# A change to a kernel

A Trainium2 kernel in raw Bass. Each change is traced through the code before it is run; then its result is given, and at the end why.

## The inputs

From the reference program:

~~~python
kernel_name = 'mk_gnn_resnorm_d4_gnn_r8_548fa7'
~~~

The reference program's inputs, by name, type and shape:

~~~text
x: float32 [6250, 128]
src: int32 [106250]
dst: int32 [106250]
edge_type_4: int32 [106250]
L0_gnn_W_proj: float32 [128, 128]
L0_gnn_a_src: float32 [1, 4, 32]
L0_gnn_a_tgt: float32 [1, 4, 32]
L0_gnn_bias: float32 [128]
L1_gnn_W_msg: float32 [128, 128]
L1_gnn_W_self: float32 [128, 128]
L1_gnn_b_self: float32 [128]
L1_gnn_gamma: float32 [128]
L1_gnn_beta: float32 [128]
L2_gnn_w_i: float32 [128]
L2_gnn_w_j: float32 [128]
L3_gnn_weight: float32 [5, 128, 128]
L3_gnn_bias: float32 [5, 128]
~~~

## The kernel

This version passes the check below. Parts that the changes do not touch are left out, as marked.

~~~python
import numpy as np
from contextlib import ExitStack
import concourse.bass as bass
from concourse import mybir
FP = mybir.dt.float32
BF = mybir.dt.bfloat16
I32 = mybir.dt.int32
ALU = mybir.AluOpType
ACT = mybir.ActivationFunctionType
AXX = mybir.AxisListType.X
RMAX = bass.bass_isa.ReduceOp.max
ds = bass.ds
P = 128
N = 6250
E = 106250
D = 128
H = 4
DR = 1 + 3 * H
DH = D // H
R = 4
NB = -(-N // P)
NP = NB * P
LAST = N - (NB - 1) * P
U = 8
RING = 4
K = -(-E // (P * U * RING)) * U * RING
GROUPS = K // U
# ... lines 28 to 32 left out
TG = -(-K // P)
KP = TG * P
W = 96
GP = P // U
WIDE = NP + W
FAR = 32768
BIG_F = 3.38e38
# ... lines 40 to 46 left out
HALF = 4 * P
class Chain:
    def __init__(self, eng, sem, start=0):
        self.eng, self.sem, self.start, self.n = eng, sem, start, 0
    def step(self, ins):
        self.n += 1
        ins.then_inc(self.sem, 1)
        self.eng.wait_ge(self.sem, self.start + self.n)
class Node:
    def __init__(self, sem, name):
        self.sums_ready = sem(f"{name}_n_sums")
        self.turned = sem(f"{name}_n_turned")
        self.taken = sem(f"{name}_n_taken")
        self.x_in, self.x_used = sem(f"{name}_n_xin"), sem(f"{name}_n_xused")
        self.chain, self.part_chain = sem(f"{name}_n_chain"), sem(f"{name}_n_pchain")
        self.root_in, self.root_out = sem(f"{name}_n_rin"), sem(f"{name}_n_rout")
        self.inverted, self.scaled = sem(f"{name}_n_inv"), sem(f"{name}_n_scaled")
        self.rows_ready, self.stored = sem(f"{name}_n_rows"), sem(f"{name}_n_stored")
        self.rows_turned, self.copied = sem(f"{name}_n_rturned"), sem(f"{name}_n_copied")
        self.multiplied, self.kept = sem(f"{name}_n_mult"), sem(f"{name}_n_kept")
        self.parts, self.parts_out = sem(f"{name}_n_parts"), sem(f"{name}_n_pout")
def per(ap, n):
    return ap.unsqueeze(len(ap.shape)).to_broadcast([*ap.shape, n])
def times(ap, n):
    return ap.unsqueeze(1).to_broadcast([ap.shape[0], n, *ap.shape[1:]])
def build(nc, x, xT, src, dst, etype, w_proj, a_src, a_tgt, bias0, w_msgT, w_selfT, b_self,
# ... lines 73 to 75 left out
    with ctx:
        def sb(name, shape, dt=FP):
            return ctx.enter_context(nc.sbuf_tensor(name, shape, dt))
        def sem(name):
            return nc.alloc_semaphore(name=name)
# ... lines 81 to 87 left out
        T0W = dram("target_terms0", (NP + W, 3 * H), BF)
# ... lines 89 to 93 left out
        T0 = dram("table0", (NP, D + H))
# ... lines 95 to 102 left out
        XBUF = sb("XBUF", [P, WIDE])
        X = XBUF[:, 0:NP].rearrange("p (b f) -> p b f", f=D)
        BIG = sb("BIG", [P, H * WIDE])
# ... lines 106 to 120 left out
        RELROW = sb("RELROW", [P, KP])
# ... lines 122 to 141 left out
        IDENT = sb("IDENT", [P, P])
# ... lines 143 to 147 left out
        SC = sb("SC", [P, 16])
# ... lines 149 to 158 left out
        ZERO = sb("ZERO", [P, P])
        G = sb("G", [P, RING, U, D + H])
# ... lines 161 to 168 left out
        GW = sb("GW", [P, 2, U, D])
        GF = G[:].rearrange("p r u f -> p (r u f)")
        SA, SX, YS, SD = (GF[:, i * 2 * HALF:(i + 1) * 2 * HALF].rearrange("p (q n) -> p q n", q=2) for i in range(4))
        SD = SD[0:DR]
        GWF = GW[:].rearrange("p q u f -> p (q u f)")
        YW = GWF[:, 0:8 * (D + H)].rearrange("p (u f) -> p u f", f=D + H)
        WS = GWF[:, 8 * (D + H):8 * (D + H) + 5 * D]
        WB = PROD[:]
        ROWT, PENT = PROD[:, 0:KP], PROD[:, KP:2 * KP]
        ST = sb("ST", [P, NB, 2 * H])
        BN6 = sb("BN6", [P, 2, 4, 6])
        SM = sb("SM", [P, 2, 4, 8])
        PS = [ctx.enter_context(nc.psum_tensor(f"PS{i}", [P, 512], FP)) for i in range(8)]
# ... lines 182 to 188 left out
        def half(turn, b):
            return turn * 2 + b, 4 - b, turn * 7 + 4 * b, turn * 7 * P + HALF * b
        def passes(eng):
# ... lines 192 to 198 stand in the diff
                              for i in range(5, 9))
            flat = lambda y: y.rearrange("p g e -> p (g e)")
            MK = BIG[:, 9 * KP:9 * KP + KP // 2].bitcast(BF).rearrange("p (g e) -> p g e", e=P)
            LB = BIG[:, 9 * KP + KP // 2:10 * KP].bitcast(BF).rearrange("p (g e) -> p g e", e=P)
            idx3 = BIG[:, 10 * KP:11 * KP].bitcast(I32)
            bmin = sb("bmin", [P, TG])
            gmin = sb("gmin", [TG, GP])
            gexp = sb("gexp", [TG, P])
            bm = sb("bm", [P, TG])
            order_i = sb("order_i", [TG, GP], I32)
            order = sb("order", [TG, GP])
# ... lines 210 to 213 left out
            iotas, red_in, red_out = sem("iotas"), sem("red_in"), sem("red_out")
            ident_ready, rows_ready, turned = sem("ident_ready"), sem("rows_ready"), sem("turned")
            base_ready, mask_ready, stored = sem("base_ready"), sem("mask_ready"), sem("stored")
# ... lines 217 to 223 stand in the diff
                    for to, of in ((DSTP[1:1 + E], dst), (SRCP[0:E], src), (TYPP[0:E], etype)):
                        sp.dma_start(to.rearrange("(a b) -> a b", b=850),
                                     of.rearrange("(a b) -> a b", b=850)).then_inc(padded, 16)
# ... lines 227 to 233 left out
                    for to, of in ((Rd, DSTP[1:]), (Rp, DSTP[0:KP * P]), (Rs, SRCP), (Rt, TYPP)):
                        sp.dma_start(to, lay(of)).then_inc(rows_in, 16)
                    sp.wait_ge(base_ready, 1)
                    sp.dma_start(BASED.rearrange("(g i) -> g i", i=GP), gmin[:]).then_inc(stored, 16)
# ... lines 238 to 241 left out
                    sp.wait_ge(mask_ready, 1)
                    sp.dma_start(MASKD.rearrange("(g p e) -> p g e", p=P, e=P), MK[:]).then_inc(stored, 16)
                    sp.wait_ge(idx3_ready, 1)
                    sp.dma_start(IDX3D, idx3).then_inc(stored, 16)
                    sp.wait_ge(base_in, 16)
# ... lines 247 to 264 stand in the diff
                    g.memset(neg[:], -1)
                    g.memset(zero, 0)
                    g.drain().then_inc(pads, 1)
# ... lines 268 to 271 left out
                    g.iota(PART[:], [[1, 1]], base=0, channel_multiplier=1,
                           allow_small_or_imprecise_dtypes=True)
                    g.iota(order_i[:], [[1, GP]], base=1, channel_multiplier=GP)
# ... lines 275 to 280 stand in the diff
                    v.memset(EPS[:], LN_EPS)
                    v.memset(ONE[:], 1.0)
                    v.memset(BASE[:], 0)
                    dve.wait_ge(iotas, 1)
                    v.tensor_scalar(IDENT[:], IOTA[:], ipart, None, ALU.is_equal).then_inc(ident_ready, 1)
# ... lines 286 to 288 left out
                    ch.step(v.tensor_scalar(order[:], order[:], float(2 * P), -4.0 * P, ALU.mult, ALU.add))
                    ch.step(v.tensor_scalar(order[:], order[:], float(2 * P * CHUNKS), None, ALU.min))
                    v.memset(XBUF[:, N:WIDE], 0.0)
                    v.memset(ZERO[:], 0.0).then_inc(zeroed, 1)
                    dve.wait_ge(x_in, 48)
# ... lines 294 to 311 stand in the diff
                    ch.step(v.tensor_reduce(SC[0:TG, 4:5], order[:], AXX, ALU.max))
# ... lines 313 to 332 stand in the diff
                            ins = v.tensor_copy(to[:, g0 * P:g1 * P], PS[2 * n + h][:, 0:(g1 - g0) * P])
                    ch.step(ins)
# ... lines 335 to 337 left out
                    dve.wait_ge(red_out, 1)
                    v.tensor_scalar(SC[:, 8:9], SC[:, 5:6], float(W), None, ALU.is_ge)
# ... lines 340 to 342 left out
                    ch.step(v.tensor_copy(FLAG[:, 0:2], SC[:, 5:7]))
                    ch.step(v.tensor_scalar(FLAG[:, 0:1], FLAG[:, 0:1], 5, None, ALU.logical_shift_right))
# ... lines 345 to 426 stand in the diff
                    v.tensor_reduce(SC[:, 14:15], ST[:, :, 0:H], XY, ALU.min)
# ... lines 428 to 435 stand in the diff
                    ch.step(v.tensor_tensor(SC[:, 1:2], SC[:, 1:2], SC[:, 0:1], ALU.add))
                    is_wide(ch, SC[:, 1:2], FLAG[:, 2:3])
                    ch.step(v.scalar_tensor_tensor(SHIFT0[:], SC[:, 0:1], SLOPE0, SC[:, 0:1], ALU.mult, ALU.max))
                    ch.step(v.tensor_scalar(NSHIFT0[:], SHIFT0[:], -1.0, None, ALU.mult))
                    ch.step(v.scalar_tensor_tensor(SC[:, 2:3], SC[:, 3:4], SLOPE0, SC[:, 3:4], ALU.mult, ALU.max))
                    ch.step(v.tensor_tensor(SC[:, 2:3], SHIFT0[:], SC[:, 2:3], ALU.subtract))
# ... lines 442 to 447 stand in the diff
            a.copy(IC[:], rows[:, 0:AHEAD]).then_inc(ready, RING)
        def next_indices(act, rows, pss, turn, b, rows_used, ready):
            k = act.snap(turn * AHEAD + (b * U + AHEAD), min_val=AHEAD, max_val=K + AHEAD - U)
            act.wait_ge(rows_used, number(pss, turn, b) + 1)
            a.copy(IC[:, b * U:(b + 1) * U], rows[:, ds(k, U)]).then_inc(ready, 1)
# ... lines 453 to 469 left out
        def place_windows(ch):
            v.tensor_scalar(BASE[:], BASE0[:], SHIFT[0:1, 0:1], float(NP), ALU.add, ALU.min)
            v.tensor_scalar(ROWT, RELROW[:], SHIFT[:, 0:1], -1.0, ALU.subtract, ALU.max)
            ch.step(v.tensor_scalar(REL[:], REL0[:], SHIFT[:, 0:1], None, ALU.subtract))
            v.tensor_scalar(ROWB[:], ROWT, 255.0, None, ALU.min)
            v.tensor_scalar(PEN[:], REL[:], 0.0, GONE, ALU.is_lt, ALU.mult)
            ch.step(v.tensor_scalar(PENT, REL[:], float(W), GONE, ALU.is_ge, ALU.mult))
            v.tensor_scalar(SHIFT[:], SHIFT[:], float(W), None, ALU.add)
            ch.step(v.tensor_tensor(PEN[:], PEN[:], PENT, ALU.add))
            pass_wait(ch.eng)
        def select(q, k):
            return v.tensor_tensor(SEL[:, q], times(IOTAP, U), per(REL[:, ds(k, U)], W), ALU.is_equal)
# ... lines 482 to 485 left out
        def window(eng, reg):
            return eng.snap(reg, min_val=0, max_val=NP)
        def add_window(dve, w, q, sum_chain, before, den_chain=None):
# ... lines 489 to 499 left out
        def load_turn(sp, reg, pss, turn, table, n, placed_rows, terms, row_in, win_in):
            for b in range(RING):
                at = sp.snap(turn * RING + (b + 1), min_val=1, max_val=GROUPS)
# ... lines 503 to 541 left out
        def start_acts(act, S):
            act.sem_inc(S.rows_ready, 1)
            act.sem_inc(S.copied, 1)
        def start_pe(pe, S):
            pe.sem_inc(S.turned, 1)
# ... lines 547 to 550 left out
        def copy_sums(act, S, n, blk, nb, with_den):
            act.wait_ge(S.turned, n + 1)
# ... lines 553 to 556 left out
        def turn_sums(pe, S, n, nb, with_den):
            pe.wait_ge(S.sums_ready, n + 1)
            pe.wait_ge(S.taken, n + 1)
            if not with_den:
                pe.wait_ge(S.kept, n + 1)
# ... lines 562 to 566 left out
            last.then_inc(S.turned, 1)
# ... lines 568 to 589 left out
        def write_rows(act, S, n, blk, nb, to, stored):
# ... lines 591 to 597 left out
            ins.then_inc(S.rows_ready, 1)
            act.wait_ge(S.rows_ready, n + 2)
            a.copy(to[:, ds(blk, nb), :], rows(NSX, nb))
        def turn_rows(pe, S, n, nb):
            pe.wait_ge(S.rows_ready, n + 2)
# ... lines 603 to 606 left out
        def copy_turned(act, S, n, nb):
            act.wait_ge(S.rows_turned, n + 2)
            act.wait_ge(S.multiplied, n + 1)
            a.copy(NST[:, 0:nb * P], PS[6][:, 0:nb * P]).then_inc(S.copied, 1)
        def load_x(sp, S, n, blk):
            sp.wait_ge(S.x_used, n + 1)
            pass_wait(sp)
            sp.dma_start(rows(XIN, 2), x[ds(blk * P, 2 * P), :].rearrange("(b p) f -> p b f", p=P)).then_inc(S.x_in, 16)
        def mix_neighbours(dve, S, n, blk, nb):
# ... lines 616 to 619 left out
            dve.wait_ge(S.turned, n + 2)
            v.tensor_copy(DEG[:, ds(blk, nb)], den[:, :, 0])
            dve.wait_ge(S.rows_ready, n + 1)
# ... lines 623 to 628 left out
            dve.wait_ge(S.x_in, n * 16 + 16)
# ... lines 630 to 634 left out
        def store_rows1(act, S, blk, nb):
            act.dma_start(T1.rearrange("(b p) f -> p b f", p=P)[:, ds(blk, nb), :], rows(NSX, nb)).then_inc(S.stored, 16)
        def self_term(pe, S, n, nb):
            pe.wait_ge(S.copied, n + 2)
            pe.wait_ge(S.kept, n + 1)
# ... lines 640 to 643 left out
        def keep_self(act, S, n, blk, nb):
            act.wait_ge(S.multiplied, n + 2)
            a.copy(HS[:, ds(blk, nb), :], rows(PS[7], nb)).then_inc(S.kept, 1)
        def messages(pe, S, n, nb):
# ... lines 648 to 651 left out
            last.then_inc(S.turned, 1)
# ... lines 653 to 684 left out
        def keep_scores(dve, S, n, blk, nb):
            ch = Chain(dve, S.part_chain, n * 5)
            both = PS[7][:, 0:2 * nb].rearrange("p (b f) -> p b f", f=2)
# ... lines 688 to 753 left out
                def _(dve):
                    with dve.If(is_general(dve)):
                        with dve.Fori(0, NODE_TURNS) as turn:
                            for b in range(2):
                                i, nb, blk, col = half(turn, b)
                                dve.wait_ge(stored[b], turn * 16 + 16)
                                v.tensor_tensor(YW[:, 4 * b:4 * b + nb, 0:D], XB[:, ds(blk, nb), :],
                                                per(RDEN[:, ds(blk, nb)], D), ALU.mult).then_inc(made, 1)
                    dve.nop()
# ... lines 763 to 769 left out
        def edges0():
            ic_ready, opened, sel_ready, pe_done = sem("e0_ic"), sem("e0_opened"), sem("e0_sel"), sem("e0_pe")
# ... lines 772 to 844 left out
                def _(pool):
                    gather_rows(pool, T0, D + H, ic_ready, opened, gathered, rows_used, 0)
# ... lines 847 to 980 left out
        def again0():
            red_in, red_out, guard_in, guard_out = sem("a0_red_in"), sem("a0_red_out"), sem("a0_gin"), sem("a0_gout")
# ... lines 983 to 986 left out
                def _(sp):
                    with sp.If(out_of_order(sp, 5)):
                        with sp.Fori(0, CHUNKS) as n:
                            load_x(sp, S, n, n * 2)
                        sp.wait_ge(S.x_in, 16 * CHUNKS)
                    sp.nop()
# ... lines 993 to 1011 left out
                def _(pool):
                    with pool.If(out_of_order(pool, 5)):
                        pool.wait_ge(red_in, 1)
                        g.partition_all_reduce(SC[:, 1:2], SC[:, 0:1], P, RMAX).then_inc(red_out, 1)
                    pool.nop()
                @block.tensor
                def _(pe):
                    with pe.If(out_of_order(pe, 5)):
                        start_pe(pe, S)
                        with pe.Fori(0, CHUNKS) as n:
                            turn_sums(pe, S, n, 2, True)
                            turn_rows(pe, S, n, 2)
                            self_term(pe, S, n, 2)
                    pe.nop()
# ... lines 1026 to 1042 left out
        def rest0():
# ... lines 1044 to 1049 left out
                def _(sp):
                    whole = NB - 1 - LEFT
                    sp.dma_start(XIN[0:LAST, whole * P:(whole + 1) * P], x[(NB - 1) * P:N]).then_inc(tail, 16)
                    sp.dma_start(rows(XIN, whole),
                                 x[LEFT * P:(NB - 1) * P].rearrange("(b p) f -> p b f", p=P)).then_inc(S.x_in, 16)
                    sp.wait_ge(tail, 16)
# ... lines 1056 to 1068 left out
                def _(pe):
                    start_pe(pe, S)
                    turn_sums(pe, S, 0, NB - LEFT, True)
                    pe.wait_ge(tri_ready, 1)
                    pe.wait_ge(deg_ready, 1)
                    t.matmul(PS[0][:, 0:NB], TRI, DEG[:], start=True, stop=True)
                    t.matmul(PS[1][:, 0:NB], ONE[:], DEG[:], start=True, stop=True).then_inc(counted, 1)
                    turn_rows(pe, S, 0, NB - LEFT)
                    self_term(pe, S, 0, NB - LEFT)
# ... lines 1078 to 1097 left out
        def edges1():
            ic_ready, opened, sel_ready, pe_done = sem("e1_ic"), sem("e1_opened"), sem("e1_sel"), sem("e1_pe")
# ... lines 1100 to 1152 left out
                def _(pool):
                    gather_rows(pool, T1, D, ic_ready, opened, gathered, pe_done, 2)
# ... lines 1155 to 1237 left out
        def again1():
# ... lines 1239 to 1241 left out
                def _(sp):
                    with sp.If(out_of_order(sp, 4)):
                        sp.sem_inc(S.stored, 16)
                        sp.sem_inc(S.parts_out, 16)
                        with sp.Fori(0, CHUNKS) as n:
                            store_rows2(sp, S, n, n * 2, 2)
                        sp.wait_ge(S.stored, 16 * CHUNKS + 16)
                        sp.wait_ge(S.parts_out, 16 * CHUNKS + 16)
                    sp.nop()
# ... lines 1251 to 1262 left out
                def _(pe):
                    with pe.If(out_of_order(pe, 4)):
                        start_pe(pe, S)
                        with pe.Fori(0, CHUNKS) as n:
                            messages(pe, S, n, 2)
                            turn_rows(pe, S, n, 2)
                            scores(pe, S, n, 2)
                    pe.nop()
                @block.vector
                def _(dve):
                    with dve.If(out_of_order(dve, 4)):
                        start_dve(dve, S)
                        dve.sem_inc(S.kept, 1)
                        with dve.Fori(0, CHUNKS) as n:
                            mix_messages(dve, S, n, n * 2, 2)
                            scales(dve, S, n * 2 + 2, n, 2)
                            keep_scores(dve, S, n, n * 2, 2)
                    dve.nop()
        def rest1():
            chain, red_in, red_out = sem("r1_chain"), sem("r1_redin"), sem("r1_redout")
# ... lines 1283 to 1286 left out
                def _(sp):
                    sp.sem_inc(S.stored, 16)
                    sp.sem_inc(S.parts_out, 16)
                    store_rows2(sp, S, 0, LEFT, nb)
                    sp.wait_ge(S.stored, 32)
                    sp.wait_ge(S.parts_out, 32)
                @block.scalar
                def _(act):
                    start_acts(act, S)
                    copy_sums(act, S, 0, LEFT, nb, False)
                    root(act, S, 1, nb)
                    root(act, S, 2, nb)
                    write_rows(act, S, 0, LEFT, nb, XB, True)
                    copy_turned(act, S, 0, nb)
                @block.tensor
                def _(pe):
                    start_pe(pe, S)
                    messages(pe, S, 0, nb)
                    turn_rows(pe, S, 0, nb)
                    scores(pe, S, 0, nb)
                @block.gpsimd
                def _(pool):
                    pool.wait_ge(red_in, 1)
                    g.partition_all_reduce(SC[:, 8:10], SC[:, 0:2], P, RMAX).then_inc(red_out, 1)
# ... lines 1311 to 1337 left out
        def exact0():
            arrived, read, chain, run_chain = sem("x0_arrived"), sem("x0_read"), sem("x0_chain"), sem("x0_run")
            ic_ready, gathered, turned, done = sem("x0_ic"), sem("x0_gathered"), sem("x0_turned"), sem("x0_done")
# ... lines 1341 to 1361 left out
                def _(act):
                    with act.If(act.value_load(FLAG[0:1, 2:3], min_val=0, max_val=1) > 0):
                        with act.Fori(0, K) as tile:
                            act.wait_ge(read, tile + 1)
                            a.copy(IC[:, 0:1], SRC[:, ds(tile, 1)]).then_inc(ic_ready, 1)
                    act.nop()
                @block.gpsimd
                def _(pool):
                    with pool.If(pool.value_load(FLAG[0:1, 2:3], min_val=0, max_val=1) > 0):
                        with pool.Fori(0, K) as tile:
                            pool.wait_ge(ic_ready, tile + 1)
                            pool.sem_inc(started, 1)
                            pool.indirect_dma_start(
                                out=G[:, 0, 0, :], out_offset=None, in_=T0,
                                in_offset=bass.IndirectOffsetOnAxis(ap=IC[:, 0:1], axis=0)).then_inc(gathered, 16)
                    pool.nop()
# ... lines 1378 to 1423 left out
        def exact2():
            arrived, read, chain, go = sem("x2_arrived"), sem("x2_read"), sem("x2_chain"), sem("x2_go")
            all_done, stored, back, shifts = sem("x2_all"), sem("x2_stored"), sem("x2_back"), sem("x2_shifts")
            ve, kept = sem("x2_ve"), sem("x2_kept")
# ... lines 1428 to 1490 left out
        def exact3():
            arrived, read, chain, go = sem("x3_arrived"), sem("x3_read"), sem("x3_chain"), sem("x3_go")
            ic_ready, gathered, turned, started = sem("x3_ic"), sem("x3_gathered"), sem("x3_turned"), sem("x3_started")
            col_ready, col_done, taken = sem("x3_col"), sem("x3_coldone"), sem("x3_taken")
            all_done, to_store, kept, listed = sem("x3_all"), sem("x3_to"), sem("x3_kept"), sem("x3_listed")
# ... lines 1496 to 1568 left out
        def edges2v_wide():
            ic_ready, opened, hot_ready, pe_done = sem("ev_ic"), sem("ev_opened"), sem("ev_hot"), sem("ev_pe")
# ... lines 1571 to 1578 left out
            with nc.Block() as block:
                @block.sync
                def _(sp):
                    with sp.If(sp.value_load(FLAG[0:1, 3:4], min_val=0, max_val=1) > 0):
                        reg = sp.alloc_register("ev_sp_base")
                        with sp.Fori(0, passes(sp)) as pss:
                            store_places(sp, placed, pss, row_out)
                            with sp.Fori(0, LAPS) as turn:
                                for b in range(RING):
# ... lines 1588 to 1590 left out
                                    at = group_of(sp, turn, b)
# ... lines 1592 to 1605 left out
                def _(pool):
                    with pool.If(pool.value_load(FLAG[0:1, 3:4], min_val=0, max_val=1) > 0):
                        gather_rows(pool, V2, 2, ic_ready, opened, gathered, rows_used, 0)
# ... lines 1609 to 1672 left out
        def edges2v_near():
# ... lines 1674 to 1687 left out
            at = 3 * WIDE
# ... lines 1689 to 1698 left out
            with nc.Block() as block:
                @block.sync
                def _(sp):
                    with sp.If(near(sp)):
                        reg = sp.alloc_register("en_sp_base")
                        sp.dma_start(LOB[:, 0, :], LOD[0:L].unsqueeze(0).to_broadcast([P, L])).then_inc(lo_in[0], 16)
                        with sp.Fori(0, passes(sp)) as pss:
                            store_places(sp, placed, pss, row_out)
                            with sp.Fori(0, LAPS) as turn:
                                for b in range(RING):
# ... lines 1709 to 1716 left out
                                    at = group_of(sp, turn, b)
# ... lines 1718 to 1853 left out
        def edges2():
            ic_ready, opened, sel_ready, pe_done = sem("e2_ic"), sem("e2_opened"), sem("e2_sel"), sem("e2_pe")
# ... lines 1856 to 1862 left out
                def _(sp):
                    with sp.If(is_general(sp)):
                        load_weights3(sp, w_in)
                        sp.wait_ge(w_in, 48)
                    sp.nop()
# ... lines 1868 to 1879 left out
                def _(pool):
                    with pool.If(is_general(pool)):
                        gather_rows(pool, T2, D, ic_ready, opened, gathered, pe_done, 2)
                    pool.nop()
# ... lines 1884 to 1938 left out
        def layer2():
# ... lines 1940 to 1949 left out
            own_ready, own_taken, sel_ready, pe_done = sem("y_own"), sem("y_taken"), sem("y_sel"), sem("y_pe")
# ... lines 1951 to 1957 left out
            C = D + 2
            PICK = PROD[:, U * C:U * C + U * NB].rearrange("p (u n) -> p u n", u=U)
            at = 3 * WIDE
# ... lines 1961 to 1967 left out
            at = U * C + U * NB
# ... lines 1969 to 1999 left out
            def sp_group(sp, turn, b):
                at = turn * RING + b
# ... lines 2002 to 2010 left out
            def sp_sums(sp, reg, first, end, keep0):
                with sp.Fori(first, end) as lap:
                    for h in range(2):
                        turn = lap * 2 + h
                        for b in range(RING):
# ... lines 2016 to 2023 left out
                            at = group_of(sp, turn, b)
# ... lines 2025 to 2135 left out
                def _(pool):
                    with pool.If(is_streamed(pool)):
                        gather_turns(pool, 0, PICKED // RING, T2, D)
                        gather_turns(pool, PICKED // RING, LAPS, T2C, C)
                    pool.nop()
# ... lines 2141 to 2342 left out
                def _(sp):
                    with sp.If(is_general(sp)):
                        sp.sem_inc(S.stored, 32)
                        with sp.Fori(0, CHUNKS) as n:
                            store_rows3(sp, S, n, n * 2, 2)
                        sp.wait_ge(S.stored, 32 * CHUNKS + 32)
                    sp.nop()
                @block.scalar
                def _(act):
                    with act.If(is_general(act)):
                        start_acts(act, S)
                        with act.Fori(0, CHUNKS) as n:
                            copy_sums(act, S, n, n * 2, 2, False)
                            root(act, S, n + 1, 2)
                            write_rows(act, S, n, n * 2, 2, X, False)
                            copy_turned(act, S, n, 2)
                    act.nop()
                @block.tensor
                def _(pe):
                    with pe.If(is_general(pe)):
                        start_pe(pe, S)
                        with pe.Fori(0, CHUNKS) as n:
                            turn_sums(pe, S, n, 2, False)
                            turn_rows(pe, S, n, 2)
                            relations(pe, S, n, 2)
                    pe.nop()
# ... lines 2369 to 2378 left out
        def rest2():
# ... lines 2380 to 2382 left out
            with nc.Block() as block:
                @block.sync
                def _(sp):
                    sp.dma_start(IDX3, IDX3D).then_inc(idx_in, 16)
                    sp.sem_inc(S.stored, 32)
                    store_rows3(sp, S, 0, LEFT, nb)
                    sp.wait_ge(S.stored, 32 + 16 * nb)
                    sp.wait_ge(idx_in, 16)
                @block.scalar
                def _(act):
                    start_acts(act, S)
                    copy_sums(act, S, 0, LEFT, nb, False)
                    root(act, S, 1, nb)
                    write_rows(act, S, 0, LEFT, nb, X, False)
                    copy_turned(act, S, 0, nb)
                @block.tensor
                def _(pe):
                    start_pe(pe, S)
                    turn_sums(pe, S, 0, nb, False)
                    turn_rows(pe, S, 0, nb)
                    relations(pe, S, 0, nb)
                @block.vector
                def _(dve):
                    start_dve(dve, S)
                    dve.sem_inc(S.kept, 1)
                    mix_weighted(dve, S, 0, LEFT, nb)
                    scales(dve, S, 1, 0, nb)
                    keep_relations(dve, S, 0, LEFT, nb)
        def edges3():
            ic_ready, turned, scanned = sem("e3_ic"), sem("e3_turned"), sem("e3_scanned")
# ... lines 2413 to 2421 left out
            with nc.Block() as block:
                @block.scalar
                def _(act):
                    first_indices(IDX3, ic_ready)
                    act.sem_inc(copied, 2)
                    with act.Fori(0, LAPS) as turn:
                        for b in range(RING):
                            i, q = turn * RING + b, 1 - b % 2
                            k = act.snap(turn * AHEAD + (b * U + AHEAD), min_val=AHEAD, max_val=K + AHEAD - U)
                            act.wait_ge(turned, i + 1)
                            a.copy(IC[:, b * U:(b + 1) * U], IDX3[:, ds(k, U)]).then_inc(ic_ready, 1)
# ... lines 2433 to 2435 left out
                            a.copy(RB[:, q, 4:8, :], PS[5 + 2 * q][:].rearrange("p (u f) -> p u f", u=4)).then_inc(copied, 1)
# ... lines 2437 to 2439 left out
                    a.copy(RB[:, 1, 4:8, :], PS[7][:].rearrange("p (u f) -> p u f", u=4)).then_inc(copied, 1)
                @block.gpsimd
                def _(pool):
                    with pool.Fori(0, LAPS) as turn:
                        for b in range(RING):
                            pool.wait_ge(ic_ready, turn * RING + b + 1)
                            pass_wait(pool)
                            gather_group(pool, T3, D, b, gathered)
# ... lines 2448 to 2471 left out
                def _(pe):
                    pe.sem_inc(back, 1)
                    with pe.Fori(0, LAPS) as turn:
                        for b in range(RING):
# ... lines 2476 to 2481 left out
                            last.then_inc(turned, 1)
# ... lines 2483 to 2489 left out
                def _(dve):
# ... lines 2491 to 2494 left out
                    with dve.Fori(0, LAPS) as turn:
                        for b in range(RING):
                            i, q = turn * RING + b, b % 2
                            dve.wait_ge(turned, i + 1)
# ... lines 2499 to 2508 left out
        def rows(ap, nb):
            return ap[:, 0:nb * P].rearrange("p (b f) -> p b f", f=D)
        def finish():
# ... lines 2512 to 2517 left out
            with nc.Block() as block:
                @block.gpsimd
                def _(pool):
                    for blk in range(NB):
                        pool.indirect_dma_start(out=AGG[:, blk, :], out_offset=None, in_=RUNS,
                                                in_offset=bass.IndirectOffsetOnAxis(ap=ENDI[:, blk:blk + 1], axis=0)
                                                ).then_inc(got[blk // 4], 16)
                def scale_part(dve, c, b0, b1):
                    dve.wait_ge(root_out, c + 1)
                    v.reciprocal(MO[:, b0:b1, 2], MO[:, b0:b1, 2]).then_inc(inverted, 1)
# ... lines 2528 to 2531 left out
                def _(dve):
                    ch = Chain(dve, chain)
                    for c, b0, b1 in parts:
                        A, Y = AGG[:, b0:b1, :], X[:, b0:b1, :]
                        dve.wait_ge(got[c], 16 * (b1 - b0))
# ... lines 2537 to 2539 left out
                        for blk in range(b0, b1):
                            ins = v.bn_stats(B6[:, blk, :], X[:, blk, :])
                        ch.step(ins)
                        for blk in range(b0, b1):
# ... lines 2544 to 2549 left out
                def _(act):
                    for c, b0, b1 in parts:
                        act.wait_ge(root_in, c + 1)
                        a.activation(MO[:, b0:b1, 2], MO[:, b0:b1, 5], ACT.Sqrt, bias=EPS[:]).then_inc(root_out, 1)
                        if c:
                            act.wait_ge(scaled, c)
                            _, p0, p1 = parts[c - 1]
                            for blk in range(p0, p1):
# ... lines 2558 to 2561 left out
                    _, p0, p1 = parts[-1]
                    for blk in range(p0, p1):
# ... lines 2564 to 2567 left out
                def _(sp):
                    for c, b0, b1 in parts:
                        sp.wait_ge(written, c + 1)
                        if b1 < NB:
                            sp.dma_start(out[b0 * P:b1 * P].rearrange("(b p) f -> p b f", p=P),
                                         X[:, b0:b1, :]).then_inc(stored, 16)
                        else:
                            if b1 - 1 > b0:
                                sp.dma_start(out[b0 * P:(NB - 1) * P].rearrange("(b p) f -> p b f", p=P),
                                             X[:, b0:NB - 1, :]).then_inc(stored, 16)
# ... lines 2578 to 2584 stand in the diff
            nc.clear_and_free_semaphores(nc.allocated_since(before))
            nc.all_engine_barrier()
def kernel(x, src, dst, edge_type_4, L0_gnn_W_proj, L0_gnn_a_src, L0_gnn_a_tgt, L0_gnn_bias, L1_gnn_W_msg,
# ... lines 2588 to 2593 left out
    arrays = {
        "x": x, "xT": x.T, "src": src, "dst": dst, "etype": edge_type_4, "w_proj": L0_gnn_W_proj,
        "a_src": row(L0_gnn_a_src), "a_tgt": row(L0_gnn_a_tgt), "bias0": row(L0_gnn_bias),
        "w_msgT": np.asarray(L1_gnn_W_msg).T, "w_selfT": np.asarray(L1_gnn_W_self).T, "b_self": row(L1_gnn_b_self),
        "gamma": row(L1_gnn_gamma), "beta": row(L1_gnn_beta), "w_i": row(L2_gnn_w_i).T, "w_j": row(L2_gnn_w_j).T,
# ... lines 2599 to 2604 left out
    args["out"] = nc.dram_tensor("out", (N, D), FP, kind="ExternalOutput").ap()
    build(nc, **args)
    return run_bass_kernel_spmd(nc, [arrays], core_ids=[0]).results[0]["out"]
~~~

## The check

Each version is built for the chip and then run in the instruction-level simulator with its race detector on. The run must end, and the outputs must be finite and agree with the reference within bounds. A version can fail by a data race, a semaphore race, a deadlock, NaN or inf, wrong values, a read of memory that it has not written, or a refusal by the build. The simulator fills memory that was never written with NaN and refuses most reads of bytes that still belong to an earlier tile.

## Change 1, to the kernel above

~~~diff
--- before.py
+++ after.py
@@ -192,7 +192,7 @@
             return eng.value_load(FLAG[0:1, 0:1], min_val=1, max_val=NP // W + 1)
         def tiles_of(eng, turn, b):
             return eng.snap(turn * (U * RING) + b * U, min_val=0, max_val=K - U)
-        def edge_lists():
+        def lists_and_table():
             tiles = lambda i: BIG[:, i * KP:(i + 1) * KP].rearrange("p (g e) -> p g e", e=P)
             Fd, Fp, Fs, Ft, F1 = (tiles(i) for i in range(5))
             Rd, Rp, Rs, Rt = (BIG[:, i * KP:(i + 1) * KP].bitcast(I32).rearrange("p (g e) -> p g e", e=P)
@@ -217,7 +217,21 @@
             base_in, chain, idx3_ready = sem("base_in"), sem("list_chain"), sem("idx3_ready")
             lo_ready, min_ready, min_turned = sem("lo_ready"), sem("min_ready"), sem("min_turned")
             ipart = SC[:, 0:1]
+            converted = sem("list_converted")
             x_in, heads, zeroed = sem("list_x_in"), sem("list_heads"), sem("list_zeroed")
+            weights_ready, based = sem("list_weights"), sem("list_based")
+            pe_done, rows_done, kept = sem("t0_pe"), sem("t0_rows"), sem("t0_kept")
+            table_out = [sem(f"t0_stored{q}") for q in range(4)]
+            spread_in, spread_out = sem("t0_red_in"), sem("t0_red_out")
+            parts_ready, parts_out = sem("t0_parts"), sem("t0_parts_out")
+            rows = T0.rearrange("(b p) f -> p b f", p=P)
+            part_rows = T0W[0:NP].rearrange("(b p) f -> p b f", p=P)
+            TPART = GWF[:, 1200:1200 + NB * 6].bitcast(BF).rearrange("p (b r h) -> p b r h", r=3, h=H)
+            TREST = GWF[:, 1600:1600 + NB * H].rearrange("p (b h) -> p b h", h=H)
+            ROW0 = GF[:, 20 * (D + H):32 * (D + H)].rearrange("p (q u f) -> p q u f", q=4, u=3)
+            chunks = [(c, c * 3, min(NB, c * 3 + 3)) for c in range(-(-NB // 3))]
+            quarters = {3: (0, 12), 7: (12, 24), 11: (24, 36), len(chunks) - 1: (36, NB)}
+            FIRST_CHUNKS = 3
             with nc.Block() as block:
                 @block.sync
                 def _(sp):
@@ -247,18 +261,36 @@
                     sp.wait_ge(stored, 64)
                     sp.dma_start(LOD[GROUPS * U * P:(GROUPS + 1) * U * P].unsqueeze(0),
                                  LOD[0:U * P].unsqueeze(0)).then_inc(stored, 16)
+                    for n, c in enumerate(quarters):
+                        p0, p1 = quarters[c]
+                        sp.wait_ge(parts_ready, n + 1)
+                        sp.dma_start(part_rows[:, p0:p1, :],
+                                     TPART[:, p0:p1].rearrange("p b r h -> p b (r h)")).then_inc(parts_out, 16)
                     sp.wait_ge(stored, 80)
+                    sp.wait_ge(parts_out, 64)
                 @block.scalar
                 def _(act):
                     act.dma_start(WS[:, 0:D], w_proj).then_inc(x_in, 16)
                     act.dma_start(SX[:, 0, 0:D], a_src.to_broadcast([P, D])).then_inc(x_in, 16)
                     act.dma_start(SX[:, 0, D:2 * D], a_tgt.to_broadcast([P, D])).then_inc(x_in, 16)
-                    act.wait_ge(x_in, 48)
                     act.wait_ge(rows_in, 64)
                     act.dma_start(XBUF[:, 0:N], xT).then_inc(x_in, 16)
+                    a.copy(Fs, Rs).then_inc(converted, 1)
+                    a.copy(Ft, Rt).then_inc(converted, 1)
+                    a.copy(Fp, Rp).then_inc(converted, 1)
                     act.wait_ge(zeroed, 1)
                     act.dma_start(T0W[NP:NP + W, :], ZERO[0:W, 0:6].bitcast(BF)).then_inc(x_in, 16)
-                    act.wait_ge(x_in, 80)
+                    for c, b0, b1 in chunks:
+                        both = PS[6 + c % 2][:, 0:(b1 - b0) * (D + 8)].rearrange("p (b f) -> p b f", f=D + 8)
+                        act.wait_ge(pe_done, c + 1)
+                        if c >= 4:
+                            act.wait_ge(table_out[c % 4], 16 * (c // 4))
+                        a.copy(ROW0[:, c % 4, 0:b1 - b0, :], both[:, :, 0:D + H]).then_inc(rows_done, 1)
+                        a.copy(ST[:, b0:b1, :], both[:, :, D:D + 8]).then_inc(kept, 1)
+                        act.wait_ge(rows_done, c + 1)
+                        act.dma_start(rows[:, b0:b1, :], ROW0[:, c % 4, 0:b1 - b0, :]).then_inc(table_out[c % 4], 16)
+                    for q in range(4):
+                        act.wait_ge(table_out[q], 16 * len(chunks[q::4]))
                 @block.gpsimd
                 def _(pool):
                     g.memset(far, FAR)
@@ -275,6 +307,8 @@
                     g.drain().then_inc(iotas, 1)
                     pool.wait_ge(red_in, 1)
                     g.partition_all_reduce(SC[:, 5:8], SC[:, 2:5], P, RMAX).then_inc(red_out, 1)
+                    pool.wait_ge(spread_in, 1)
+                    g.partition_all_reduce(SC[:, 8:12], SC[:, 0:4], P, RMAX).then_inc(spread_out, 1)
                 @block.vector
                 def _(dve):
                     ch = Chain(dve, chain)
@@ -294,18 +328,17 @@
                     v.tensor_tensor(YS[:, 0, 0:D], WS[:, 0:D], SX[:, 0, 0:D], ALU.mult).then_inc(heads, 1)
                     v.tensor_tensor(YS[:, 0, D:2 * D], WS[:, 0:D], SX[:, 0, D:2 * D], ALU.mult).then_inc(heads, 1)
                     dve.wait_ge(heads, 2)
-                    v.tensor_reduce(WS[:, D:D + 8], YS[:, 0, 0:2 * D].rearrange("p (h d) -> p h d", d=DH), AXX, ALU.add)
+                    v.tensor_reduce(WS[:, D:D + 8], YS[:, 0, 0:2 * D].rearrange("p (h d) -> p h d", d=DH), AXX,
+                                    ALU.add).then_inc(weights_ready, 1)
                     dve.wait_ge(rows_in, 64)
-                    v.tensor_copy(Fd, Rd)
-                    v.tensor_copy(Fp, Rp)
-                    v.tensor_copy(Fs, Rs)
-                    ch.step(v.tensor_copy(Ft, Rt))
+                    ch.step(v.tensor_copy(Fd, Rd))
                     ch.step(v.tensor_reduce(bmin[:], Fd, AXX, ALU.min))
                     dve.sem_inc(min_ready, 1)
+                    dve.wait_ge(converted, 1)
                     ch.step(v.tensor_scalar(Rs, Rs, P - 1, None, ALU.bitwise_and))
                     v.tensor_copy(LB, Rs).then_inc(lo_ready, 1)
                     dve.wait_ge(min_turned, 1)
-                    ch.step(v.tensor_reduce(gmin[:], PS[6][0:TG, 0:P].rearrange("g (i u) -> g i u", u=U), AXX, ALU.min))
+                    ch.step(v.tensor_reduce(gmin[:], PS[6][0:TG, 384:384 + P].rearrange("g (i u) -> g i u", u=U), AXX, ALU.min))
                     ch.step(v.tensor_scalar(gmin[:], gmin[:], float(NP - W), None, ALU.min))
                     dve.sem_inc(base_ready, 1)
                     ch.step(v.tensor_tensor(order[:], order[:], gmin[:], ALU.subtract))
@@ -313,20 +346,22 @@
                     ch.step(v.tensor_copy(gexp[:].rearrange("g (i u) -> g i u", u=U), per(gmin[:], U)))
                     dve.sem_inc(min_ready, 1)
                     dve.wait_ge(min_turned, 2)
-                    ch.step(v.tensor_copy(bm[:], PS[7][:, 0:TG]))
+                    ch.step(v.tensor_copy(bm[:], PS[7][:, 384:384 + TG]))
+                    dve.sem_inc(based, 1)
+                    v.tensor_tensor(RELROW[:].rearrange("p (g e) -> p g e", e=P), Fd, per(bm[:], P), ALU.subtract)
+                    dve.wait_ge(converted, 3)
+                    ch.step(v.scalar_tensor_tensor(Ft, Ft, float(NP), Fs, ALU.mult, ALU.add))
+                    dve.sem_inc(rows_ready, 1)
+                    ch.step(v.tensor_tensor(F1, Fp, Fd, ALU.not_equal))
+                    ch.step(v.tensor_scalar(F1, F1, -2.0, 1.0, ALU.mult, ALU.add))
+                    ch.step(v.tensor_scalar(MK[:], F1, BIG_F, None, ALU.mult))
+                    dve.sem_inc(mask_ready, 1)
                     ch.step(v.scalar_tensor_tensor(F1, Fd, float(N), Fd, ALU.is_lt, ALU.mult))
                     ch.step(v.tensor_tensor(F1, F1, per(bm[:], P), ALU.subtract))
                     ch.step(v.tensor_reduce(SC[:, 2:3], flat(F1), AXX, ALU.max))
                     ch.step(v.tensor_tensor(F1, Fp, Fd, ALU.subtract))
                     ch.step(v.tensor_reduce(SC[:, 3:4], flat(F1), AXX, ALU.max))
                     dve.sem_inc(red_in, 1)
-                    ch.step(v.tensor_tensor(F1, Fp, Fd, ALU.not_equal))
-                    v.tensor_tensor(RELROW[:].rearrange("p (g e) -> p g e", e=P), Fd, per(bm[:], P), ALU.subtract)
-                    ch.step(v.scalar_tensor_tensor(Ft, Ft, float(NP), Fs, ALU.mult, ALU.add))
-                    dve.sem_inc(rows_ready, 1)
-                    ch.step(v.tensor_scalar(F1, F1, -2.0, 1.0, ALU.mult, ALU.add))
-                    ch.step(v.tensor_scalar(MK[:], F1, BIG_F, None, ALU.mult))
-                    dve.sem_inc(mask_ready, 1)
                     for n, to in enumerate((REL0, SRC, idx3)):
                         for h, (g0, g1) in enumerate(((0, 4), (4, TG))):
                             dve.wait_ge(turned, 2 * n + h + 1)
@@ -345,82 +380,16 @@
                     ch.step(v.tensor_scalar(FLAG[:, 0:1], FLAG[:, 0:1], 171, None, ALU.mult))
                     ch.step(v.tensor_scalar(FLAG[:, 0:1], FLAG[:, 0:1], 9, None, ALU.logical_shift_right))
                     ch.step(v.tensor_scalar(FLAG[:, 0:1], FLAG[:, 0:1], 1, None, ALU.add))
-                @block.tensor
-                def _(pe):
-                    pe.wait_ge(ident_ready, 1)
-                    pe.wait_ge(min_ready, 1)
-                    t.transpose(PS[6][0:TG, 0:P], bmin[:], IDENT[:]).then_inc(min_turned, 1)
-                    pe.wait_ge(min_ready, 2)
-                    t.transpose(PS[7][:, 0:TG], gexp[:], IDENT[0:TG, 0:TG]).then_inc(min_turned, 1)
-                    pe.wait_ge(rows_ready, 1)
-                    for n, lst in enumerate((RELROW[:].rearrange("p (g e) -> p g e", e=P), Fs, Ft)):
-                        for h, (g0, g1) in enumerate(((0, 4), (4, TG))):
-                            for i in range(g0, g1):
-                                last = t.transpose(PS[2 * n + h][:, (i - g0) * P:(i - g0 + 1) * P],
-                                                   lst[:, i, :], IDENT[:])
-                            last.then_inc(turned, 1)
-        def table0():
-            pe_done, rows_done, kept = sem("t0_pe"), sem("t0_rows"), sem("t0_kept")
-            stored = [sem(f"t0_stored{q}") for q in range(4)]
-            red_in, red_out, chain = sem("t0_red_in"), sem("t0_red_out"), sem("t0_chain")
-            parts_ready, parts_out = sem("t0_parts"), sem("t0_parts_out")
-            rows = T0.rearrange("(b p) f -> p b f", p=P)
-            part_rows = T0W[0:NP].rearrange("(b p) f -> p b f", p=P)
-            TPART = GWF[:, 1200:1200 + NB * 6].bitcast(BF).rearrange("p (b r h) -> p b r h", r=3, h=H)
-            TREST = GWF[:, 1600:1600 + NB * H].rearrange("p (b h) -> p b h", h=H)
-            ROW0 = GF[:, 20 * (D + H):32 * (D + H)].rearrange("p (q u f) -> p q u f", q=4, u=3)
-            chunks = [(c, c * 3, min(NB, c * 3 + 3)) for c in range(-(-NB // 3))]
-            quarters = {3: (0, 12), 7: (12, 24), 11: (24, 36), len(chunks) - 1: (36, NB)}
-            with nc.Block() as block:
-                @block.sync
-                def _(sp):
-                    n = 0
-                    for c, b0, b1 in chunks:
-                        sp.wait_ge(rows_done, c + 1)
-                        sp.dma_start(rows[:, b0:b1, :], ROW0[:, c % 4, 0:b1 - b0, :]).then_inc(stored[c % 4], 16)
-                        if c in quarters:
-                            p0, p1 = quarters[c]
-                            n += 1
-                            sp.wait_ge(parts_ready, n)
-                            sp.dma_start(part_rows[:, p0:p1, :],
-                                         TPART[:, p0:p1].rearrange("p b r h -> p b (r h)")).then_inc(parts_out, 16)
-                    sp.wait_ge(parts_out, 64)
-                    for q in range(4):
-                        sp.wait_ge(stored[q], 16 * len(chunks[q::4]))
-                @block.tensor
-                def _(pe):
-                    for c, b0, b1 in chunks:
-                        if c >= 4:
-                            pe.wait_ge(kept, c - 3)
-                        for blk in range(b0, b1):
-                            at = (blk - b0) * (D + 8)
-                            last = t.matmul(PS[c % 4][:, at:at + D + 8], XBUF[:, blk * P:(blk + 1) * P], WS[:, 0:D + 8],
-                                            start=True, stop=True)
-                        last.then_inc(pe_done, 1)
-                @block.gpsimd
-                def _(pool):
-                    pool.wait_ge(red_in, 1)
-                    g.partition_all_reduce(SC[:, 8:12], SC[:, 0:4], P, RMAX).then_inc(red_out, 1)
-                @block.vector
-                def _(dve):
-                    ch = Chain(dve, chain)
-                    for c, b0, b1 in chunks:
-                        both = PS[c % 4][:, 0:(b1 - b0) * (D + 8)].rearrange("p (b f) -> p b f", f=D + 8)
-                        dve.wait_ge(pe_done, c + 1)
-                        if c >= 4:
-                            dve.wait_ge(stored[c % 4], 16 * (c // 4))
-                        v.tensor_copy(ROW0[:, c % 4, 0:b1 - b0, :], both[:, :, 0:D + H]).then_inc(rows_done, 1)
-                        v.tensor_copy(ST[:, b0:b1, :], both[:, :, D:D + 8]).then_inc(kept, 1)
-                        if c in quarters:
-                            p0, p1 = quarters[c]
-                            T, PT, RT = ST[:, p0:p1, H:8], TPART[:, p0:p1], TREST[:, p0:p1]
-                            dve.wait_ge(kept, c + 1)
-                            ch.step(v.tensor_copy(PT[:, :, 0, :], T))
-                            ch.step(v.tensor_tensor(RT, T, PT[:, :, 0, :], ALU.subtract))
-                            ch.step(v.tensor_copy(PT[:, :, 1, :], RT))
-                            ch.step(v.tensor_tensor(RT, RT, PT[:, :, 1, :], ALU.subtract))
-                            ch.step(v.tensor_copy(PT[:, :, 2, :], RT))
-                            dve.sem_inc(parts_ready, 1)
+                    for c in quarters:
+                        p0, p1 = quarters[c]
+                        T, PT, RT = ST[:, p0:p1, H:8], TPART[:, p0:p1], TREST[:, p0:p1]
+                        dve.wait_ge(kept, c + 1)
+                        ch.step(v.tensor_copy(PT[:, :, 0, :], T))
+                        ch.step(v.tensor_tensor(RT, T, PT[:, :, 0, :], ALU.subtract))
+                        ch.step(v.tensor_copy(PT[:, :, 1, :], RT))
+                        ch.step(v.tensor_tensor(RT, RT, PT[:, :, 1, :], ALU.subtract))
+                        ch.step(v.tensor_copy(PT[:, :, 2, :], RT))
+                        dve.sem_inc(parts_ready, 1)
                     XY = mybir.AxisListType.XY
                     v.tensor_reduce(SC[:, 12:13], ST[:, :, 0:H], XY, ALU.max)
                     v.tensor_reduce(SC[:, 13:14], ST[:, :, H:8], XY, ALU.max)
@@ -428,8 +397,8 @@
                     ch.step(v.tensor_reduce(SC[:, 15:16], ST[:, :, H:8], XY, ALU.min))
                     v.tensor_copy(SC[:, 0:2], SC[:, 12:14])
                     ch.step(v.tensor_scalar(SC[:, 2:4], SC[:, 14:16], -1.0, None, ALU.mult))
-                    dve.sem_inc(red_in, 1)
-                    dve.wait_ge(red_out, 1)
+                    dve.sem_inc(spread_in, 1)
+                    dve.wait_ge(spread_out, 1)
                     ch.step(v.tensor_tensor(SC[:, 0:1], SC[:, 8:9], SC[:, 9:10], ALU.add))
                     ch.step(v.tensor_tensor(SC[:, 1:2], SC[:, 10:11], SC[:, 11:12], ALU.add))
                     ch.step(v.tensor_scalar(SC[:, 3:4], SC[:, 1:2], -1.0, None, ALU.mult))
@@ -442,6 +411,35 @@
                     ch.step(v.tensor_scalar(SC[:, 2:3], SC[:, 2:3], CLEAR, None, ALU.is_gt))
                     ch.step(v.tensor_copy(FLAG[:, 5:6], SC[:, 2:3]))
                     ch.step(v.tensor_tensor(FLAG[:, 5:6], FLAG[:, 5:6], FLAG[:, 4:5], ALU.max))
+                @block.tensor
+                def _(pe):
+                    pe.wait_ge(ident_ready, 1)
+                    pe.wait_ge(min_ready, 1)
+                    t.transpose(PS[6][0:TG, 384:384 + P], bmin[:], IDENT[:]).then_inc(min_turned, 1)
+                    pe.wait_ge(min_ready, 2)
+                    t.transpose(PS[7][:, 384:384 + TG], gexp[:], IDENT[0:TG, 0:TG]).then_inc(min_turned, 1)
+                    def table_chunk(c, b0, b1):
+                        if c >= 2:
+                            pe.wait_ge(kept, c - 1)
+                        for blk in range(b0, b1):
+                            at = (blk - b0) * (D + 8)
+                            done = t.matmul(PS[6 + c % 2][:, at:at + D + 8], XBUF[:, blk * P:(blk + 1) * P],
+                                            WS[:, 0:D + 8], start=True, stop=True)
+                        done.then_inc(pe_done, 1)
+                    pe.wait_ge(based, 1)
+                    pe.wait_ge(weights_ready, 1)
+                    pe.wait_ge(x_in, 80)
+                    for chunk in chunks[:FIRST_CHUNKS]:
+                        table_chunk(*chunk)
+                    pe.wait_ge(rows_ready, 1)
+                    for n, lst in enumerate((RELROW[:].rearrange("p (g e) -> p g e", e=P), Fs, Ft)):
+                        for h, (g0, g1) in enumerate(((0, 4), (4, TG))):
+                            for i in range(g0, g1):
+                                last = t.transpose(PS[2 * n + h][:, (i - g0) * P:(i - g0 + 1) * P],
+                                                   lst[:, i, :], IDENT[:])
+                            last.then_inc(turned, 1)
+                    for chunk in chunks[FIRST_CHUNKS:]:
+                        table_chunk(*chunk)
         def number(pss, turn, b):
             return (pss * LAPS + turn) * RING + b
         def first_indices(rows, ready):
@@ -2578,7 +2576,7 @@
                                 sp.wait_ge(stored, 16 * c + 16)
                             sp.dma_start(out[(NB - 1) * P:N], X[0:LAST, NB - 1, :]).then_inc(stored, 16)
                     sp.wait_ge(stored, 16 * len(parts) + (16 if (NB - 1) % 4 else 0))
-        for stage in (edge_lists, table0, exact0, edges0, again0, rest0, edges1, again1, rest1, exact2, edges2v_wide,
+        for stage in (lists_and_table, exact0, edges0, again0, rest0, edges1, again1, rest1, exact2, edges2v_wide,
                       edges2v_near, scale_rows, edges2, layer2, again2, rest2, edges3, exact3, finish):
             before = nc.snapshot_sems()
             stage()
~~~

### Trace

1. Hunks in order.
   - `edge_lists` becomes `lists_and_table`; new semaphores `converted`, `weights_ready`, `based`, four `table_out`, `spread_*`, `parts_*`, plus views TPART, TREST, ROW0.
   - sync: four stores of TPART, on `parts_out`.
   - scalar: `act.wait_ge(x_in, 48)` and the final x_in 80 wait removed; three int copies, the chunk copies and the T0 stores added.
   - gpsimd: a second partition reduce.
   - vector: `weights_ready`; three casts moved away; PS[6] and PS[7] columns moved to 384 onward; RELROW and the mask moved up; the quarters appended.
   - tensor: table matmuls in PS[6] and PS[7], before and after the list transposes.
   - The stage list loses `table0`.

2. Space and aliasing of the views. GF has 4*8*132 = 4224 columns. ROW0 takes 2640 to 4224. YS starts at 2048 and uses 256 columns, to 2304; SX uses 1024 to 1280. No overlap. In GWF (2048 columns), WS starts at 1056 and uses 136, to 1192; TPART takes 1200 to 1494, TREST 1600 to 1796. These are disjoint.

3. PSUM columns. A chunk writes 3*136 = 408 columns, which overlaps column 384. Could chunk 0 overwrite the bmin transpose before it is read? The tensor queue does `pe.wait_ge(based, 1)`; `based` follows `ch.step(v.tensor_copy(bm[:], PS[7][:, 384:384 + TG]))`, which follows the chained gmin read of PS[6]. Both reads are complete before chunk 0.

4. Bank reuse by chunks. NB = 49 gives 17 chunks, the last with one block. Chunk 2 needs kept >= 1, meaning chunk 0 was copied; chunk 3 needs 2; chunk 16 needs 15, so chunk 14 is out of PS[6]. The `rows_done` copy precedes the `kept` copy on ScalarE, whose queue the Trainium skill's PSUM page calls strict FIFO. While the tensor engine writes one of PS[6] and PS[7], ScalarE reads the other. The list transposes use PS[0] to PS[5], each read after its own `turned` count. No bank conflict appears.

5. ROW0 slots. Chunk 4 reuses slot 0 after `table_out[0]` >= 16; chunk 16 after 64. Each slot has one semaphore and at most one store in flight. Final counts are 80, 64, 64, 64 for 5, 4, 4, 4 chunks. Each store waits `rows_done` >= c + 1, the copy it sends.

6. The scalar casts. Act waits `rows_in` >= 64, then copies Fs, Ft, Fp from int32 in SBUF to fp32, a legal ScalarE use. The vector engine masks Rs in place: is Rs already read? `dve.wait_ge(converted, 1)` meets the first increment, the Fs copy from Rs, and the three increments come from one FIFO engine. Ft and Fp are read by the vector engine only after converted >= 3, and `rows_ready` follows that for the tensor engine's reading of Fs. F1 is rewritten after the chained MK write. This holds.

7. Cycles. Act reaches `pe_done` after its casts and `zeroed`, which the vector engine raises early. Tensor chunks 0 to 2 need `based`, `weights_ready` and x_in 80, none of which needs `turned`. The vector engine then waits for `turned`, which needs `rows_ready`, already given. Chunks 3 to 16 need act only. The quarters wait kept >= 4, 8, 12, 17; the sync queue then waits parts_ready 1 to 4. The second pool reduce waits `spread_in` after the first. No cycle in the printed lines.

8. x_in. Its increments are: w_proj 16, a_src 16, a_tgt 16, xT 16, T0W padding 16, total 80. The tensor wait for 80 takes all five, so it is unambiguous. The vector queue has `dve.wait_ge(x_in, 48)` ahead of the products of WS and SX. Before the change act did `act.wait_ge(x_in, 48)` before it issued xT, so 48 could only mean the first three loads. That line is gone.

9. Is another line standing in for it? Act now does `act.wait_ge(rows_in, 64)` before xT. rows_in comes from the sync queue's DMAs of Rd, Rp, Rs, Rt; their printed predecessors are the list copies. Nothing printed there waits for x_in. The vector engine's own rows_in wait does not order xT after its x_in wait either. Neither rows_in >= 64 nor act's casts imply that a_src has landed.

10. Can the sum be reached another way? The Trainium skill's DMA page says completion is not FIFO per issuing engine, that engines post +1 each, and that HWDGE writes 16 - k at once; two DMAs in flight on one semaphore can fill each other's count. Example: w_proj 16, a_src 16, a_tgt 8 of 16, xT 8 of 16 gives 48, and the vector engine reads SX[:, 0, D:2*D] with parts not landed. The T0W padding store adds a further source, as `zeroed` is raised before the vector engine's x_in wait. In time, the small loads will usually be long finished when rows_in reaches 64, since list copies through DRAM come first. That is timing, not an order.

11. Other shared semaphores. `stored` waits 64 before the fifth store and then 80. `parts_out` is waited only at its total of 64. `heads` is unchanged. SC[:, 0:2] is rewritten after IDENT is built, and SC[:, 8:12] is written by the second reduce after `spread_in`, later than the printed vector use of column 8. None of these reopens the question.

12. Forecast. The chunk pipeline, the views and the queue order close. The one open place is x_in: the wait for 48 can be met by increments of xT or the padding store in place of the loads it stands for, and no printed line orders those later DMAs after it. Values would likely come out right in the simulated timing, so the finding would come from the detector as an ambiguous wait rather than as wrong data. A data race on WS or SX is the same gap seen from the memory side, and ranks after it.

Verdict before the run: it fails with a semaphore race (chance of passing: 17 in 100).

### Result

The version failed with a semaphore race.

~~~text
SemaphoreRace: Activation (I-97) increments semaphore 120:list_x_in from 48 to 64 and is not ordered after DVE (I-239)'s wait for it >= 48, which can be met by Activation (I-93) (incremented it to 16), Activation (I-94) (incremented it to 32), Activation (I-95) (incremented it to 48) and also by Activation (I-94) (incremented it to 32), Activation (I-95) (incremented it to 48) and this update: on hardware the wait may pass after either.
~~~

## Trying a fix

Step 8, completed by steps 9 and 10, found it: Activation I-93 to I-95 are the three loads counted by the DVE wait I-239 for 48, and I-97, from 48 to 64, is the `xT` load. The removed `act.wait_ge(x_in, 48)` must order it after them.

~~~diff
--- before.py
+++ after.py
@@ -274,4 +274,5 @@
                     act.dma_start(SX[:, 0, 0:D], a_src.to_broadcast([P, D])).then_inc(x_in, 16)
                     act.dma_start(SX[:, 0, D:2 * D], a_tgt.to_broadcast([P, D])).then_inc(x_in, 16)
+                    act.wait_ge(x_in, 48)
                     act.wait_ge(rows_in, 64)
                     act.dma_start(XBUF[:, 0:N], xT).then_inc(x_in, 16)
~~~

Only the three loads can meet the restored wait, because `xT` and the padding store are issued behind it. Both later increments therefore follow the ones the vector wait counted, and the total stays 80 for the tensor queue. The loads need no other engine, so no cycle is added. The remaining risk is a second fault in the merged stage that the first hid; the printed PSUM columns, `ROW0` slots and `kept` counts close. Chance of passing: 85 in 100.

The patched version passed the check.

The run confirms that the restored `act.wait_ge(x_in, 48)` closes the reported race; the patched version was not run on a chip. The patch cures the fault: the same wait also holds back the padding store's increment. It gives up the early issue of `xT`, and the casts behind it, before the three loads land. "must order it after them" is too strong: a semaphore of its own for `xT`, and another for the padding store, would also do.

## Why change 1 failed

An increment that a wait for at least a count did not count is safe when it is ordered after the wait, or after the increments that the wait did count. Before the change the scalar queue's own wait gave the second of these. The rule rests on the Trainium skill's DMA page, where a later DMA's completions can fill a shared count.

That page reports stale reads from a shared count on trn2, so WS or SX might be multiplied before landing on a chip. The `rows_in` delay makes it unlikely.

The trace in hindsight. Steps 8 to 10 decided it, and they hold. The result settles the doubt of step 9, which rested partly on left-out sync lines: `rows_in` does not order the `xT` load after the vector wait. The message names one increment, so the padding store of step 10 stays a further likely source; the patched version puts it behind the restored wait too. The data race of step 12 is the memory side of the same gap, and the check of the patched version reports none. The pass also bears out the view, PSUM and count arguments of steps 2 to 7 in the simulator.

To carry over. When a change removes a queue's own wait between DMAs that raise one semaphore, check whether any engine waits for a partial count on it that the later DMAs can now fill.
